# A change to a kernel

A Trainium2 kernel in raw Bass. Each change is traced through the code before it is run; then its result is given, and at the end why.

## The inputs

From the reference program:

~~~python
kernel_name = 'mk_conv_seq_d2_conv_nchw512_101b3e'
~~~

The reference program's inputs, by name, type and shape:

~~~text
x: float32 [8, 512, 32, 32]
L0_conv_gn_w: float32 [512]
L0_conv_gn_b: float32 [512]
L0_conv_qkv_w: float32 [1536, 512]
L0_conv_qkv_b: float32 [1536]
L0_conv_proj_w: float32 [512, 512]
L0_conv_proj_b: float32 [512]
L1_conv_wq: float32 [512, 512]
L1_conv_wk: float32 [512, 512]
L1_conv_wv: float32 [512, 512]
L1_conv_wo: float32 [512, 512]
L1_conv_ln_w: float32 [512]
L1_conv_ln_b: float32 [512]
~~~

## The kernel

This version passes the check below. Parts that the changes do not touch are left out, as marked.

~~~python
from contextlib import ExitStack
from dataclasses import dataclass
import numpy as np
import concourse.bass as bass
from concourse import mybir
ALU = mybir.AluOpType
ACT = mybir.ActivationFunctionType
F32 = mybir.dt.float32
F32R = mybir.dt.float32r
AX_X = mybir.AxisListType.X
P = 128
HALF = 512
BATCH, C, N = 8, 512, 1024
CT = C // P
NT = N // P
HEADS, HD = 8, 64
# ... lines 17 to 26 left out
ALL_HEADS, ALL_PAIRS = BATCH * HEADS, BATCH * PAIRS
STEPS = NT
# ... lines 29 to 31 left out
EPILOGUE = [("o", BATCH - 1, t, i) for t in range(CT) for i in range(2)]
# ... lines 33 to 40 left out
def parts_by_step():
    at = {}
    def put(h, s, u, parts=HALF_UNITS):
        at.setdefault((h, s), []).append((u, parts))
# ... lines 45 to 47 left out
    for g in range(ALL_PAIRS):
# ... lines 49 to 64 left out
        if kind == 2 and b0 + 1 < BATCH:
            put(a, 2, ("g", b0 + 1, 0))
            put(a, 5, ("g", b0 + 1, 1))
    return at
PARTS = parts_by_step()
UNITS = {at: [u for u, parts in us if 1 in parts] for at, us in PARTS.items()}
# ... lines 71 to 75 left out
PIECES = list(dict.fromkeys(piece_of(u) for u in UNIT_ORDER if u[0] in "vkqo" and u[0] != "vt"))
W_SLOTS = 2
# ... lines 78 to 84 left out
def max_tile(h, s):
    if s < AHEAD:
        return h, NT - AHEAD + s
# ... lines 88 to 91 left out
READ_BEHIND = dict(m=8, k=26, q=26, v=12, vt=28, o=26, g=22)
def bank_events():
    events, at, last = [], 0, {}
    def take(e, closed=None):
        if e not in last:
            events.append((e, closed))
        last[e] = at
    for u in PROLOGUE:
        at += 12
        take(u)
    for h in range(ALL_HEADS):
        for s in range(STEPS):
            block = max_tile(h, s)
            at += 7
            if block:
                take(("m", *block, 0), before(h, s))
            for u, parts in PARTS.get((h, s), []):
                at += {"g": 1, "vt": 2}.get(u[0], 6 * len(parts))
                take(u)
            at += 5
            if block:
                take(("m", *block, 1))
    for u in EPILOGUE:
        at += 12
        take(u)
    return events, last
def assign_banks():
    events, end = bank_events()
    until, holder, bank, had = [0] * BANKS, [None] * BANKS, {}, {}
    for e, closed in events:
        open_banks = [i for i in range(BANKS) if closed is None or holder[i] not in UNITS.get(closed, [])]
# ... lines 123 to 132 left out
class FirstLayer:
    ctx: ExitStack
    programs: dict
    shared: dict
    signals: dict
FIRST = []
def attention_layer(nc, x, w_pieces, bias_half, bias_v, bias_o, gn_wb, x1, consts):
# ... lines 140 to 147 left out
    xs = sb("x_tiles", [P, CT, N])
# ... lines 149 to 154 left out
    v1 = sb("v_high", [P, 2, NT, 3, HD], F32R)
    v2 = sb("v_low", [P, 2, NT, 3, HD], F32R)
# ... lines 157 to 164 left out
    mcol = sb("row_max", [P, 2, 2, NT])
    mtop = sb("row_max_top", [P, 2, NT], F32R)
# ... lines 167 to 173 left out
    dcol = sb("den_columns", [P, 2, NT])
    rcol = sb("rec_columns", [P, 2, NT])
# ... lines 176 to 180 left out
    raw2 = xs[:, :, :].rearrange("p c n -> p (c n)").rearrange("p (w m o) -> p w m o", w=2, m=CT)
# ... lines 182 to 207 left out
    bn2 = Count([(b, t, i) for b in range(BATCH) for t in range(CT) for i in range(2)])
    bt = Count([(b, t) for b in range(BATCH) for t in range(CT)])
    gst = Count([(b, w) for b in range(BATCH) for w in ("dev", "mean", "sq", "esum", "var", "ws", "bs")])
    in_turn = []
    for b in range(BATCH):
        in_turn += ([("r", b - 2)] if b > 1 else []) + [("x", b)]
    xin = Count(in_turn + [("r", BATCH - 2), ("r", BATCH - 1)], 16)
    xout = Count(list(range(BATCH)), 16)
# ... lines 216 to 219 left out
    h32 = Count([(0, 0)] + [(b, t) for b in range(1, BATCH) for t in range(CT)])
    def place(w):
# ... lines 222 to 227 left out
        return (xs[:, 2 * i, 0:HALF], xs[:, 2 * i, HALF:N].bitcast(F32R), xs[:, 2 * i + 1, 0:HALF].bitcast(F32R))
    def place_use(w):
        return (w, 1) if w < EARLY else (EARLY + (w - EARLY) % 2, (w - EARLY) // 2 + 1)
    def tensor(pe, then):
        mm = nc.tensor.matmul
        def max_count(h, i, n):
            return (h * NT + i) * 2 + n + 1
        def fill_free(u):
            w = HAD_BANK[u]
            if w is None:
# ... lines 238 to 250 left out
        def project(u, parts):
# ... lines 252 to 254 left out
            slot = m % W_SLOTS
            high, low = (oh, ol) if u[0] == "o" else (hh, hl)
            if 0 in parts:
# ... lines 258 to 260 left out
                else:
                    pe.wait_ge(s_w[slot], 32 * (m // W_SLOTS))
# ... lines 263 to 267 left out
            for c in [2 * part + j for part in parts for j in range(2)]:
# ... lines 269 to 271 left out
                w1, w2 = wh[:, slot, c * P:(c + 1) * P], wl[:, slot, c * P:(c + 1) * P]
                mm(fill[:, :], w1, high[:, c, cols], start=(c == 0), stop=False)
                mm(fill[:, :], w1, low[:, c, cols], start=False, stop=False)
# ... lines 275 to 277 left out
        def turn_v(u):
# ... lines 279 to 281 left out
            for j in range(NT // 2):
# ... lines 283 to 323 left out
        def scores(h, s):
# ... lines 325 to 327 left out
            else:
                pe.wait_ge(s_mx, 2 * (NT - AHEAD))
# ... lines 330 to 397 left out
        def last_output(t, out):
            m = PIECES.index(("o", BATCH - 1, t))
            slot = m % W_SLOTS
            pe.wait_ge(s_w[slot], 32 * (m // W_SLOTS))
            pe.wait_ge(s_ol, ALL_PAIRS)
            pe.wait_ge(s_oh, ALL_PAIRS)
            for i in range(2):
                cols = slice(i * HALF, (i + 1) * HALF)
                for c in range(CT):
                    w1, w2 = wh[:, slot, c * P:(c + 1) * P], wl[:, slot, c * P:(c + 1) * P]
# ... lines 408 to 412 left out
    def scalar(act, then):
        def split_high(w):
            raw, high, _ = place(w)
# ... lines 416 to 467 left out
        def normed_full(b, t):
            act.wait_ge(s_gab, b + 1)
            a, c = gs[:, 6, t:t + 1], gs[:, 7, t:t + 1]
            nc.scalar.activation(xs[:, t, :], xs[:, t, :], ACT.Identity, bias=c, scale=a).then_inc(s_h32, 1)
        def normed_high(b, t):
# ... lines 473 to 478 left out
            nc.scalar.activation(hh[:, t, :], xs[:, t, :], ACT.Copy).then_inc(s_hh, 1)
# ... lines 480 to 489 left out
        def step(h, s):
# ... lines 491 to 497 left out
            if h % HEADS == 5 and b < BATCH and 1 <= s <= 4:
                normed_full(b, s - 1)
            if h % HEADS == 5 and b < BATCH and s >= 5:
                normed_high(b, s - 5)
            if h % HEADS == 6 and b < BATCH and s == 0:
# ... lines 503 to 524 left out
    def vector(dve, then):
        stt, tt = nc.vector.scalar_tensor_tensor, nc.vector.tensor_tensor
        def split_low(w):
            raw, high, low = place(w)
            dve.wait_ge(s_rawh, w + 1)
            tt(low, raw, high.bitcast(F32), ALU.subtract).then_inc(s_rawl, 1)
# ... lines 531 to 534 left out
        def normed_first(t):
            nc.vector.tensor_scalar(xs[:, t, :], xs[:, t, :], gs[:, 6, t:t + 1], gs[:, 7, t:t + 1], ALU.mult,
                                    ALU.add).then_inc(s_f32, 1)
        def reduce_max(h, i, n):
            m = (h * NT + i) * 2 + n
            dve.wait_ge(s_max, m + 1)
            nc.vector.reduce_max(mcol[:, h % 2, n, i:i + 1], max_bank(h, i, n)[:, :], AX_X).then_inc(s_mx, 1)
        def top_of_halves(h, i):
            blocks = slice(4 * i, 4 * i + 4)
            dve.wait_ge(s_mx, (h * NT + 4 * i + 4) * 2)
# ... lines 545 to 580 left out
        def last_residual(t, out):
            dve.wait_ge(s_unit, unit(("o", BATCH - 1, t, 1)))
            dve.wait_ge(s_xin[t], xin(("r", BATCH - 1)))
            stt(out=xs[:, t, :], in0=out, scalar=bo[:, t:t + 1], in1=xs[:, t, :],
                op0=ALU.add, op1=ALU.add).then_inc(s_x1, 2)
        def residual(u):
            _, b, t, i = u
# ... lines 588 to 590 left out
            stt(out=xs[:, t, cols], in0=fill_of(u)[:, :], scalar=bo[:, t:t + 1], in1=xs[:, t, cols],
# ... lines 592 to 623 left out
        def tile_stats(b, t):
# ... lines 625 to 627 left out
            for i in range(2):
                nc.vector.bn_stats(bst[:, i, :], xs[:, t, i * HALF:(i + 1) * HALF]).then_inc(s_bn, 1)
# ... lines 630 to 632 left out
        def normed_low(b, t):
            dve.wait_ge(s_hh, bt((b, t)))
            tt(hl[:, t, :], xs[:, t, :], hh[:, t, :].bitcast(F32), ALU.subtract).then_inc(s_hl, 1)
# ... lines 636 to 643 left out
        def step(h, s):
# ... lines 645 to 660 left out
            if b < BATCH:
# ... lines 662 to 710 left out
        then(dve, lambda: o_low(ALL_PAIRS - 1), last_residual)
    def gpsimd(pool, then):
        def normalise(h):
            a = h % 2
            rows = slice(a * HD, (a + 1) * HD)
            pool.wait_ge(s_rb[a], 16 * (h // 2 + 1))
            pool.wait_ge(s_nd, 2 * h + 2)
            if a == 1:
                pool.wait_ge(s_rstd, min((h + 3) // HEADS + 1, BATCH))
            nc.gpsimd.tensor_tensor(on[rows, :], nd[rows, a, :], on[rows, :], ALU.mult).then_inc(s_on, 1)
# ... lines 721 to 733 left out
        for h in range(1, ALL_HEADS):
            b = h // HEADS + 1
            if h % HEADS == 5 and b < BATCH:
# ... lines 737 to 740 left out
    def sync(sp, early, then, raw4):
# ... lines 742 to 748 left out
        def store_split(w):
            _, high, low = place(w)
# ... lines 751 to 753 left out
            sp.dma_start(to[1], low.bitcast(F32)).then_inc(s_split[place_use(w)[0]], 16)
        def load_piece(m):
            slot = m % W_SLOTS
# ... lines 757 to 763 left out
            sp.dma_start(wh[:, slot, :].bitcast(F32), src[0]).then_inc(s_w[slot], 16)
            sp.dma_start(wl[:, slot, :].bitcast(F32), src[1]).then_inc(s_w[slot], 16)
# ... lines 766 to 796 left out
        def load_x(b, t):
# ... lines 798 to 802 left out
            sp.dma_start(xs[:, t, :], x[b, t * P:(t + 1) * P, :]).then_inc(s_xin[t], 16)
        def load_residual(b, t):
            if b + 1 < BATCH:
# ... lines 806 to 808 left out
            sp.dma_start(xs[:, t, :], x[b, t * P:(t + 1) * P, :]).then_inc(s_xin[t], 16)
        def store(b, t):
            sp.wait_ge(s_x1, oo(("o", b, t, 1)))
            sp.dma_start(x1[b, t * P:(t + 1) * P, :], xs[:, t, :]).then_inc(s_xout[t], 16)
        def after_store(b, t):
            if b + 2 < BATCH:
                load_x(b + 2, t)
        def step(h, s):
# ... lines 817 to 838 left out
            for u in here:
# ... lines 840 to 843 left out
                if u[0] == "o" and u[3] == 0 and u[2] > 0:
                    store(u[1], u[2] - 1)
                if u[0] == "o" and u[3] == 1 and u[2] > 0:
                    after_store(u[1], u[2] - 1)
            if h >= HEADS and h % HEADS == 2 and s == 2:
                store(h // HEADS - 1, CT - 1)
# ... lines 850 to 853 left out
            if h == ALL_HEADS - 3 and s == 0:
                for i in range(2):
                    for c in (2 * i, 2 * i + 1):
                        sp.wait_ge(s_xout[c], xout(BATCH - 2))
                    sp.dma_start(raw2[:, i, :, :], raw4[i]).then_inc(s_raw2, 16)
            if h % HEADS == 6 and s == 2 and h // HEADS + 1 < BATCH:
# ... lines 860 to 883 left out
        for t in range(CT):
            load_residual(BATCH - 1, t)
        rec_to_row(ALL_HEADS - 1)
        then(sp, lambda: rec_to_rows(ALL_HEADS - 1),
             lambda t: load_piece(PIECES.index(("o", BATCH - 1, t)) + W_SLOTS), lambda t: store(BATCH - 1, t))
    def tokens_before(b, c):
        return s_xout[c], xout(b)
    FIRST.append(FirstLayer(
        ctx, dict(tensor=tensor, scalar=scalar, vector=vector, gpsimd=gpsimd, sync=sync),
        dict(tiles=tiles, wv_p=wv_p, wo_p=wo_p),
        dict(s_sc=s_sc, s_p32=s_p32, s_pl=s_pl, s_plu=s_plu, s_mx=s_mx, s_nd=s_nd, s_kql=s_kql, s_vl=s_vl, s_ol=s_ol,
             s_oh=s_oh, s_on=s_on, s_x1=s_x1, s_unit=s_unit, s_mrow=s_mrow, s_raw2l=s_raw2l, s_raw2h=s_raw2h,
             stored=tokens_before, residual_done=lambda t: oo(("o", BATCH - 1, t, 1)),
             units_read=(kq(("q", ALL_PAIRS - 1, 1)), vt(("vt", ALL_PAIRS - 1, 1))),
             turned=unit(("vt", ALL_PAIRS - 1, 1)))))
    places.close()
TOP = 256
RT = TOP // P
LN_EPS = 1e-5
TOP_SCALE = C ** -0.5
CLIP = 80.0
FINITE = 3.4028234663852886e38
# ... lines 906 to 934 stand in the diff
        i = until.index(min(until))
        slot[u], last[u] = i, holder[i]
        until[i], holder[i] = n + HELD.get(u[0], 2), u
    return slot, last
SLOT1, HOLDER1 = tile_slots()
def top_layer(nc, x1, y, raw4, ln_wb, shapes_only, ident):
    first = FIRST.pop()
    mem, told = first.shared, first.signals
    with first.ctx as ctx:
        def sb(name, shape, dt=F32):
            return ctx.enter_context(nc.sbuf_tensor(name, shape, dt))
        def sem(name):
            return ctx.enter_context(nc.semaphore(name))
        def flat(ap):
            return ap.rearrange("p a b -> p (a b)")
        def whole(ap):
            return ap.rearrange("p a b c -> p (a b c)")
        changed = [sb(f"x_changed{i}", [P, RT, C]) for i in range(2)]
        ys, xr = sb("y_tiles", [P, 2, N]), sb("x1_again", [P, 2, N])
        wq, wk = (sb(n, [P, 2, CT, C], F32R) for n in ("wq_parts", "wk_parts"))
        x1_tiles, ww = [], []
        for i in range(2):
# ... lines 957 to 959 left out
        sel, flags = sb("chosen", [P, NT, TOP], F32R), sb("flags", [P, N])
        xsp, lnb = sb("x_chosen_parts", [P, 2, CT, TOP], F32R), sb("ln_weight_bias", [P, 2, C])
        back, xrow = [], []
        for i in range(2):
            back.append(sb(f"x_back{i}", [P, NT // 2, C]))
# ... lines 965 to 981 left out
        imp, impf = sb("importance", [P, 2, NT]), sb("importance_finite", [P, NT], U32)
        cnt, st = sb("counts", [P, 5, NT]), sb("ln_parts", [P, 2, 6])
        mv, rs, sm = sb("ln_mean_var", [P, RT, 2]), sb("ln_rstd", [P, 3, RT]), sb("softmax_small", [P, 4, RT])
        idf, idx, carry = sb("id_full", [P, RT]), sb("id_whole", [P, 3, RT], U32), sb("carry1", [P, 1])
        numb = sb("token_numbers", [P, NT], F32R)
# ... lines 987 to 1005 left out
        ALL = range(BATCH)
        unit = Count([u for u in UNITS1 if u[0] != "o"])
        hi = lo = Count([u for u in UNITS1 if u[0] in SPLIT1])
        im = Count([(k, b) for b in ALL for k in ("probe", "zero", "guard")])
        cn = Count([(k, b) for b in ALL for k in [("c", t) for t in range(NT)] + ["s1", "s2"]])
# ... lines 1011 to 1013 left out
        sf = Count([(k, b) for b in ALL for k in ("scale", "probe", "zero", "guard", "clip", "max", "neg", "recip",
                                                   "norm0", "norm1")])
        def slot(u):
            return ring[:, SLOT1[u], :]
        def second_tensor(pe, last_output):
            mm, tr = nc.tensor.matmul, nc.tensor.transpose
            def free(u):
                w = HOLDER1[u]
                if w is None:
                    if SLOT1[u] < 2:
                        pe.wait_ge(told["s_p32"], TILES)
                    elif SLOT1[u] == 2:
                        pe.wait_ge(told["s_mx"], 2 * NT * ALL_HEADS)
# ... lines 1027 to 1030 left out
                else:
                    b = w[-1]
                    if w[0] == "t":
                        pe.wait_ge(a_sq, NT * b + 2 * w[1] + 2)
# ... lines 1035 to 1038 left out
                    elif w[0] == "rows":
                        pe.wait_ge(d_cnt, cn((("c", NT - 1), b)))
                    elif w[0] == "id":
# ... lines 1042 to 1054 left out
                return slot(u)
            def to_tokens(u):
                _, i, b = u
# ... lines 1058 to 1066 left out
            def turn_back(u):
                _, c, b = u
                out = free(u)
                for n in range(NT):
                    if c == 0 and n % (NT // 2) == 0:
                        pe.wait_ge(s_back[n // (NT // 2)], 16 * (b + 1))
                    done = tr(out[:, n * P:(n + 1) * P], back[n // (NT // 2)][:, n % (NT // 2), c * P:(c + 1) * P],
                              ident[:, :])
                done.then_inc(s_unit, 1)
            def output(u):
                _, t, b = u
# ... lines 1078 to 1090 left out
            def spread_importance(u):
                out = free(u)
                pe.wait_ge(d_imp, im(("guard", u[1])))
                for t in range(NT):
                    done = tr(out[:, t * P:(t + 1) * P], imp[:, 1, t:t + 1].broadcast_to([P, P]), ident[:, :])
                done.then_inc(s_unit, 1)
            def chosen_numbers(u):
# ... lines 1098 to 1100 left out
                for t in range(NT):
                    done = mm(out[:, 0:TOP], numb[:, t:t + 1].broadcast_to([P, P]), sel[:, t, :],
                              start=(t == 0), stop=(t == NT - 1))
# ... lines 1104 to 1123 left out
            def project(u, w):
                out = free(u)
                pe.wait_ge(d_lo, lo(("xs", u[1])))
# ... lines 1127 to 1133 left out
            def top_scores(u):
                out = free(u)
                pe.wait_ge(d_lo, lo(("qt", u[1])))
                pe.wait_ge(d_lo, lo(("kt", u[1])))
# ... lines 1138 to 1151 left out
            def change(u):
# ... lines 1153 to 1155 left out
                pe.wait_ge(d_lo, lo(("at", u[1])))
# ... lines 1157 to 1162 left out
            for i in ROUNDS:
                for u in round_order(i):
# ... lines 1165 to 1169 left out
                    elif kind == "rows":
                        spread_importance(u)
                    elif kind == "id":
# ... lines 1173 to 1175 left out
                    elif kind == "xs":
# ... lines 1177 to 1191 left out
                    elif kind == "qt":
                        pe.wait_ge(d_ln, ln(("q", "b1", b)))
                        to_channels(u, qn)
                    elif kind == "kt":
# ... lines 1196 to 1199 left out
                    elif kind == "at":
# ... lines 1201 to 1203 left out
        def second_scalar(act, last_o_high):
            act_ = nc.scalar.activation
            high_of = dict(xs=flat(xsp[:, 0, :, :]), qt=flat(q_t[:, 0, :, :]), kt=flat(k_t[:, 0, :, :]),
                           at=flat(a_t[:, 0, :, :]))
            def tokens(u):
                _, i, b = u
# ... lines 1210 to 1215 left out
                act_(tok[:, i % 2, :], slot(u), ACT.Copy).then_inc(a_tok, 1)
                for a in range(2):
                    if a == 0:
                        act.wait_ge(a_tok, m + 1)
                    if i == 0 and a == 0 and b > 0:
                        act.wait_ge(d_imp, im(("guard", b - 1)))
                    act_(slot(u)[:, a * C:(a + 1) * C], slot(u)[:, a * C:(a + 1) * C], ACT.Square,
                         accum_out=imp[:, 0, 2 * i + a:2 * i + a + 1]).then_inc(a_sq, 1)
            def turned_back(u):
                _, c, b = u
# ... lines 1226 to 1228 left out
                act_(xf[:, c, :], slot(u), ACT.Copy).then_inc(a_xf, 1)
                act_(xh[:, c, :], slot(u), ACT.Copy).then_inc(a_xh, 1)
            def rows_high(b):
                for r in range(RT):
                    act.wait_ge(s_gath[r], 16 * (b + 1))
                if b > 0:
                    act.wait_ge(s_unit, unit(("u", b - 1)))
                act_(flat(xrow[0][:, :, :]), flat(xsel[:, :, :]), ACT.Copy).then_inc(a_row, 1)
            def weighed(u):
                b = u[1]
                act.wait_ge(s_unit, unit(u))
                if b > 1:
                    for r in range(RT):
                        act.wait_ge(s_scat[r], 16 * (b - 1))
                act_(flat(changed[b % 2][:, :, :]), slot(u), ACT.Copy).then_inc(a_z, 1)
            def high(u):
                to = high_of[u[0]]
                act.wait_ge(s_unit, unit(u))
                act_(to, slot(u)[:, 0:to.shape[1]], ACT.Copy).then_inc(a_hi, 1)
            def exps(b):
                act.wait_ge(d_sm, sf(("neg", b)))
                for r in range(RT):
                    act_(ex[:, r, :], sc[:, r, :], ACT.Exp, bias=sm[:, 0, r:r + 1],
                         accum_out=sm[:, 1, r:r + 1]).then_inc(a_ex, 1)
            def product_high(j):
                act.wait_ge(s_unit, unit(("w", j, 0)))
                act_(ww_row[0][:, j * N:(j + 1) * N], slot(("w", j, 0)), ACT.Copy).then_inc(a_w, 1)
            def weights_high(i):
# ... lines 1257 to 1263 stand in the diff
                        tokens(u)
                    elif u[0] == "w":
                        product_high(u[1])
                        if u[1] == 0:
                            last_o_high()
                        else:
                            weights_high(0)
                            weights_high(1)
                    elif u[0] == "x":
                        turned_back(u)
                    elif u[0] == "u":
                        weighed(u)
                    elif u[0] == "s":
# ... lines 1277 to 1282 stand in the diff
                           qt=[flat(q_t[:, i, :, :]) for i in range(2)], kt=[flat(k_t[:, i, :, :]) for i in range(2)],
                           at=[flat(a_t[:, i, :, :]) for i in range(2)])
            def guard(b):
                dve.wait_ge(a_sq, NT * (b + 1))
                v.tensor_scalar(impf[:, :], imp[:, 0, :], 0.0, 0.0, ALU.mult, ALU.is_equal).then_inc(d_imp, 1)
                v.memset(imp[:, 1, :], 0.0).then_inc(d_imp, 1)
                dve.wait_ge(d_imp, im(("zero", b)))
                v.memset(carry[:, :], 0.0)
                v.copy_predicated(imp[:, 1, :], impf[:, :], imp[:, 0, :]).then_inc(d_imp, 1)
            def count(b, t):
                src = slot(("rows", b))
                if t == 0:
                    dve.wait_ge(s_unit, unit(("rows", b)))
                mine = imp[:, 1, t:t + 1]
                ones = junk[:, t % 2, :]
                if t > 1:
                    dve.wait_ge(d_cnt, cn((("c", t - 2), b)))
                if t > 0:
                    v.tensor_scalar(ones[:, 0:t * P], src[:, 0:t * P], mine, 0.0, ALU.is_ge, ALU.add,
                                    accum_out=cnt[:, 0, t:t + 1])
                v.tensor_scalar(ones[:, t * P:N], src[:, t * P:N], mine, 0.0, ALU.is_gt, ALU.add,
                                accum_out=cnt[:, 1, t:t + 1])
                v.scalar_tensor_tensor(out=equal[:, t % 2, :], in0=src[:, t * P:(t + 1) * P], scalar=mine,
                                       in1=lower[:, :], op0=ALU.is_equal, op1=ALU.mult,
                                       accum_out=cnt[:, 2, t:t + 1]).then_inc(d_cnt, 1)
            def choose(b):
                dve.wait_ge(d_cnt, cn((("c", NT - 1), b)))
                v.tensor_tensor(cnt[:, 3, :], cnt[:, 0, :], cnt[:, 1, :], ALU.add).then_inc(d_cnt, 1)
                dve.wait_ge(d_cnt, cn(("s1", b)))
                v.tensor_tensor(cnt[:, 4, :], cnt[:, 2, :], cnt[:, 3, :], ALU.add).then_inc(d_cnt, 1)
                dve.wait_ge(d_cnt, cn(("s2", b)))
                if b > 0:
                    dve.wait_ge(s_unit, unit(("id", b - 1)))
                for t in range(NT):
                    done = v.tensor_scalar(sel[:, t, :], ranks[:, :], cnt[:, 4, t:t + 1], None, ALU.is_equal)
                done.then_inc(d_sel, 1)
            def numbers(b):
                src = slot(("id", b))
                dve.wait_ge(s_unit, unit(("id", b)))
                for r in range(RT):
                    v.scalar_tensor_tensor(out=junk[:, r, 0:P], in0=src[:, r * P:(r + 1) * P], scalar=1.0,
                                           in1=ident[:, :], op0=ALU.mult, op1=ALU.mult,
                                           accum_out=idf[:, r:r + 1]).then_inc(d_id, 1)
                dve.wait_ge(d_id, ids((1, b)))
                if b > 2:
                    for r in range(RT):
                        dve.wait_ge(s_scat[r], 16 * (b - 2))
                v.tensor_copy(idx[:, b % 3, :], idf[:, :]).then_inc(d_id, 1)
            def rows_low(b):
                dve.wait_ge(a_row, b + 1)
                v.tensor_tensor(flat(xrow[1][:, :, :]), flat(xsel[:, :, :]), flat(xrow[0][:, :, :]).bitcast(F32),
                                ALU.subtract).then_inc(d_row, 1)
            def y_tile(t, b):
                u, m = ("e", t, b), CT * b + t
                dve.wait_ge(s_unit, unit(u))
                dve.wait_ge(s_again[t % 2], 16 * (2 * b + t // 2 + 1))
                if m > 1:
                    dve.wait_ge(s_out[m % 2], 16 * (m // 2))
                else:
                    for c in range(CT):
                        dve.wait_ge(*told["stored"](BATCH - 1, c))
                v.tensor_tensor(ys[:, m % 2, :], slot(u), xr[:, t % 2, :], ALU.add).then_inc(d_y, 1)
            def low(u):
                to = part_of[u[0]]
                dve.wait_ge(a_hi, hi(u))
                v.tensor_tensor(to[1], slot(u)[:, 0:to[0].shape[1]], to[0].bitcast(F32), ALU.subtract
                                ).then_inc(d_lo, 1)
            def layer_norm(w, b):
                src, to = slot((w, b)), qn if w == "q" else kn
                dve.wait_ge(s_unit, unit((w, b)))
                for r in range(RT):
                    v.bn_stats(st[:, r, :], src[:, r * C:(r + 1) * C]).then_inc(d_ln, 1)
                    dve.wait_ge(d_ln, ln((w, f"s{r}", b)))
                    v.memset(carry[:, :], 0.0)
                    v.bn_aggr(mv[:, r, :], st[:, r, :]).then_inc(d_ln, 1)
                dve.wait_ge(d_ln, ln((w, "a1", b)))
                v.tensor_scalar(rs[:, 0, :], mv[:, :, 1], LN_EPS, None, ALU.add).then_inc(d_ln, 1)
                dve.wait_ge(p_pow, 2 * b + "qk".index(w) + 1)
                for r in range(RT):
                    v.scalar_tensor_tensor(out=to[:, r, :], in0=src[:, r * C:(r + 1) * C], scalar=mv[:, r, 0:1],
                                           in1=lnb[:, 0, :], op0=ALU.subtract, op1=ALU.mult).then_inc(d_ln, 1)
                    dve.wait_ge(d_ln, ln((w, f"w{r}", b)))
                    v.scalar_tensor_tensor(out=to[:, r, :], in0=to[:, r, :], scalar=rs[:, 1, r:r + 1],
                                           in1=lnb[:, 1, :], op0=ALU.mult, op1=ALU.add).then_inc(d_ln, 1)
            def softmax_in(b):
                src = slot(("s", b)).rearrange("p (r c) -> p r c", r=RT)[:, :, 0:TOP]
                step = lambda k: dve.wait_ge(d_sm, sf((k, b)))
                dve.wait_ge(s_unit, unit(("s", b)))
                v.tensor_scalar(ex[:, :, :], src, TOP_SCALE, None, ALU.mult).then_inc(d_sm, 1)
                step("scale")
                v.tensor_scalar(fin[:, :, :], ex[:, :, :], 0.0, 0.0, ALU.mult, ALU.is_equal).then_inc(d_sm, 1)
                v.memset(sc[:, :, :], 0.0).then_inc(d_sm, 1)
                step("zero")
                v.memset(carry[:, :], 0.0)
                v.copy_predicated(sc[:, :, :], fin[:, :, :], ex[:, :, :]).then_inc(d_sm, 1)
                step("guard")
                v.tensor_scalar(sc[:, :, :], sc[:, :, :], CLIP, -CLIP, ALU.min, ALU.max).then_inc(d_sm, 1)
                step("clip")
                v.reduce_max(sm[:, 3, :], sc[:, :, :], AX_X).then_inc(d_sm, 1)
                step("max")
                v.tensor_scalar(sm[:, 0, :], sm[:, 3, :], -1.0, None, ALU.mult).then_inc(d_sm, 1)
            def softmax_out(b):
                step = lambda k: dve.wait_ge(d_sm, sf((k, b)))
                dve.wait_ge(a_ex, RT * (b + 1))
                v.reciprocal(sm[:, 2, :], sm[:, 1, :]).then_inc(d_sm, 1)
                step("recip")
                for r in range(RT):
                    v.tensor_scalar(sc[:, r, :], ex[:, r, :], sm[:, 2, r:r + 1], None, ALU.mult).then_inc(d_sm, 1)
            for i in range(2):
                dve.wait_ge(told["s_mrow"][i], 16 * ALL_HEADS)
            v.memset(cnt[:, 0, 0:1], 0.0).then_inc(d_set, 1)
            v.memset(rs[:, 2, :], -0.5).then_inc(d_set, 1)
            dve.wait_ge(s_load_w, 16 * 2)
            v.tensor_scalar(flags[:, 0:P], lower[:, :], 1.0, 0.0, ALU.mult, ALU.add,
                            accum_out=idf[:, 0:1]).then_inc(d_set, 1)
            dve.wait_ge(d_set, 3)
            for t in range(NT):
                done = v.tensor_scalar(numb[:, t:t + 1], idf[:, 0:1], float(t * P), None, ALU.add)
            done.then_inc(d_set, 1)
            def product_low(j):
                src = slot(("w", j, 0))
                dve.wait_ge(s_unit, unit(("w", j, 0)))
                dve.wait_ge(a_w, j + 1)
                v.tensor_tensor(ww_row[1][:, j * N:(j + 1) * N], src, ww_row[0][:, j * N:(j + 1) * N].bitcast(F32),
                                ALU.subtract).then_inc(d_w, 1)
            last_o_low()
            product_low(0)
            guard(0)
            for t in range(2):
                count(0, t)
            product_low(1)
            for t in range(2, NT):
# ... lines 1415 to 1482 stand in the diff
                pool.wait_ge(d_ln, ln((w, "eps", b)))
                nc.gpsimd.tensor_tensor(rs[:, 1, :], rs[:, 0, :], rs[:, 2, :], ALU.pow).then_inc(p_pow, 1)
            def gather(b):
                pool.wait_ge(d_id, ids(("whole", b)))
                for j in range(2):
                    pool.wait_ge(s_tokd[j], 16 * 2 * (b + 1))
                if b > 0:
                    pool.wait_ge(s_unit, unit(("xs", b - 1)))
                    pool.wait_ge(d_row, b)
                else:
                    pool.wait_ge(told["s_oh"], ALL_PAIRS)
                    pool.wait_ge(told["s_ol"], ALL_PAIRS)
                for r in range(RT):
                    nc.gpsimd.indirect_dma_start(xsel[:, r, :], None, xtok[b % 4],
                                                 bass.IndirectOffsetOnAxis(idx[:, b % 3, r:r + 1], 0)
                                                 ).then_inc(s_gath[r], 16)
            def scatter(b):
                pool.wait_ge(a_z, b + 1)
                for r in range(RT):
                    pool.wait_ge(s_gath[r], 16 * (b + 1))
                for r in range(RT):
                    nc.gpsimd.indirect_dma_start(xtok[b % 4], bass.IndirectOffsetOnAxis(idx[:, b % 3, r:r + 1], 0),
                                                 changed[b % 2][:, r, :], None).then_inc(s_scat[r], 16)
            def x_low(b):
                for c in range(CT):
                    pool.wait_ge(a_xf, CT * b + c + 1)
                    pool.wait_ge(a_xh, CT * b + c + 1)
                    nc.gpsimd.tensor_tensor(xl[:, c, :], xf[:, c, :], xh[:, c, :].bitcast(F32),
                                            ALU.subtract).then_inc(p_xl, 1)
            def weights_low(i):
                row = (wq_row, wk_row)[i]
                pool.wait_ge(a_wqk, i + 1)
                nc.gpsimd.tensor_tensor(row[:, CT * C:2 * CT * C], raw_row, row[:, 0:CT * C].bitcast(F32),
                                        ALU.subtract).then_inc(p_wqk, 1)
            pool.wait_ge(d_set, 2)
# ... lines 1518 to 1525 stand in the diff
                    rstd("k", a)
                elif b is not None and i > 0:
                    rstd("q", b)
# ... lines 1529 to 1534 stand in the diff
            for c in range(CT):
                if b > 0:
                    sp.wait_ge(s_unit, unit(("t", CT - 1, b - 1)))
                else:
                    sp.wait_ge(told["s_sc"], (ALL_HEADS - 2) * STEPS)
                sp.wait_ge(*told["stored"](b, c))
                sp.dma_start(x1f[c], x1[b, c * P:(c + 1) * P, :]).then_inc(s_in[c], 16)
        def second_sync_early(sp):
            load(sp, 0)
            sp.wait_ge(told["s_unit"], told["turned"])
            sp.dma_start(ranks[:, :], shapes_only[:, 0:TOP]).then_inc(s_load_w, 16)
            sp.dma_start(lower[:, :], shapes_only[:, TOP:TOP + P]).then_inc(s_load_w, 16)
        def second_sync(sp, last_reciprocals, last_piece, last_store):
            def load_again(b, c):
                n = CT * b + c
                if n > 1:
                    sp.wait_ge(d_y, n - 1)
                else:
                    sp.wait_ge(*told["stored"](BATCH - 1, 2 + n))
                sp.dma_start(xr[:, c % 2, :], x1[b, c * P:(c + 1) * P, :]).then_inc(s_again[c % 2], 16)
            def load_back(b):
                for r in range(RT):
                    sp.wait_ge(s_scat[r], 16 * (b + 1))
                if b > 0:
                    sp.wait_ge(s_unit, unit(("x", CT - 1, b - 1)))
                for i in range(2):
                    sp.dma_start(back[i][:, :, :], xtok[b % 4][i * HALF:(i + 1) * HALF, :].rearrange(
                        "(n p) c -> p n c", p=P)).then_inc(s_back[i], 16)
            def store_tokens(b, i):
                sp.wait_ge(a_tok, CT * b + i + 1)
                if i == 0 and b > 3:
                    for j in range(2):
                        sp.wait_ge(s_back[j], 16 * (b - 3))
                sp.dma_start(xtok[b % 4][2 * i * P:(2 * i + 2) * P, :].rearrange("(a p) c -> p a c", p=P),
                             tok[:, i % 2, :].rearrange("p (a c) -> p a c", a=2)).then_inc(s_tokd[i % 2], 16)
            def store(b, t):
                m = CT * b + t
                sp.wait_ge(d_y, m + 1)
                sp.dma_start(y[b, t * P:(t + 1) * P, :], ys[:, m % 2, :]).then_inc(s_out[m % 2], 16)
            def load_weights(i):
                if i == 0:
                    sp.wait_ge(told["s_on"], ALL_HEADS)
                else:
                    sp.wait_ge(p_wqk, 1)
                sp.dma_start(raw_row, raw4[2 + i].rearrange("p m o -> p (m o)")).then_inc(s_wr, 16)
            last_reciprocals()
            sp.wait_ge(told["s_sc"], TILES)
            sp.dma_start(lnb[:, 0, :], ln_wb[0:1, :].broadcast_to([P, C])).then_inc(s_lnb, 16)
            sp.dma_start(lnb[:, 1, :], ln_wb[1:2, :].broadcast_to([P, C])).then_inc(s_lnb, 16)
            store_tokens(0, 0)
            store_tokens(0, 1)
            load_weights(0)
            store_tokens(0, 2)
            store_tokens(0, 3)
            load(sp, 1)
            last_piece(0)
            load_weights(1)
# ... lines 1592 to 1627 stand in the diff
        block = ctx.enter_context(nc.Block())
        @block.tensor
        def _(pe):
            first.programs["tensor"](pe, second_tensor)
        @block.scalar
        def _(act):
            first.programs["scalar"](act, second_scalar)
        @block.vector
        def _(dve):
            first.programs["vector"](dve, second_vector)
        @block.gpsimd
        def _(pool):
            first.programs["gpsimd"](pool, second_gpsimd)
        @block.sync
        def _(sp):
            first.programs["sync"](sp, second_sync_early, second_sync, raw4)
def make_constants(nc, ctx):
    ident = ctx.enter_context(nc.sbuf_tensor("identity", [P, P], F32))
    gmat = ctx.enter_context(nc.sbuf_tensor("group_mean", [P, P], F32))
    s_const = ctx.enter_context(nc.semaphore("s_const"))
    with nc.Block() as block:
        @block.gpsimd
        def _(pool):
# ... lines 1651 to 1669 left out
def kernel(**inputs):
# ... lines 1671 to 1675 left out
    order = np.arange(P)
    arrays = dict(
        x=np.ascontiguousarray(a["x"].reshape(BATCH, C, N)),
# ... lines 1679 to 1687 left out
        shapes=np.concatenate([np.tile(np.arange(TOP), (P, 1)), order[None, :] < order[:, None]],
# ... lines 1689 to 1692 left out
    out = nc.dram_tensor("out", [BATCH, C, N], F32, kind="ExternalOutput").ap()
    x1 = nc.dram_tensor("x1", [BATCH, C, N], F32).ap()
# ... lines 1695 to 1701 left out
~~~

## The check

Each version is built for the chip and then run in the instruction-level simulator with its race detector on. The run must end, and the outputs must be finite and agree with the reference within bounds. A version can fail by a data race, a semaphore race, a deadlock, NaN or inf, wrong values, a read of memory that it has not written, or a refusal by the build. The simulator fills memory that was never written with NaN and refuses most reads of bytes that still belong to an earlier tile.

## Change 1, to the kernel above

~~~diff
--- before.py
+++ after.py
@@ -906,29 +906,33 @@
 def batch(b):
     return b if 0 <= b < BATCH else None
 def batches_of(i):
-    return [batch(b) for b in (i + 2, i + 1, i, i - 1)]
+    return [batch(b) for b in (i + 3, i + 2, i + 1, i, i - 1)]
 BF16, U32 = mybir.dt.bfloat16, mybir.dt.uint32
 ROUNDS = range(-2, BATCH + 1)
 def round_order(i):
-    t, a, b, c = batches_of(i)
+    n, t, a, b, c = batches_of(i)
     if i == -2:
         order = [("t", 0, t), ("t", 1, t), ("w", 0, t), ("t", 2, t), ("t", 3, t), ("w", 1, t), ("rows", t), ("o", 0, t),
-                 ("o", 1, t), ("id", t)]
+                 ("t", 0, n), ("t", 1, n), ("o", 1, t), ("t", 2, n), ("t", 3, n), ("id", t)]
     elif i == -1:
-        order = [("t", 0, t), ("t", 1, t), ("o", 2, a), ("xs", a), ("t", 2, t), ("t", 3, t), ("q", a), ("rows", t),
-                 ("k", a), ("o", 3, a)]
+        order = [("o", 2, a), ("xs", a), ("q", a), ("rows", t), ("k", a), ("t", 0, n), ("t", 1, n), ("qt", a),
+                 ("t", 2, n), ("t", 3, n), ("kt", a), ("o", 3, a), ("s", a)]
     elif i == 0:
-        order = [("t", 0, t), ("t", 1, t), ("qt", b), ("kt", b), ("t", 2, t), ("t", 3, t), ("id", a), ("rows", t),
-                 ("xs", a), ("s", b), ("at", b), ("u", b), ("id", t)]
+        order = [("at", b), ("id", a), ("u", b), ("rows", t), ("t", 0, n), ("t", 1, n), ("xs", a), ("t", 2, n),
+                 ("t", 3, n)]
+    elif i == 1:
+        order = [("q", b), ("k", b), ("x", 0, c), ("x", 1, c), ("qt", b), ("kt", b), ("x", 2, c), ("x", 3, c), ("s", b),
+                 ("e", 0, c), ("id", a), ("rows", t), ("t", 0, n), ("t", 1, n), ("e", 1, c), ("at", b), ("xs", a),
+                 ("t", 2, n), ("t", 3, n), ("e", 2, c), ("u", b), ("id", t), ("e", 3, c)]
     else:
-        order = [("q", b), ("t", 0, t), ("t", 1, t), ("k", b), ("t", 2, t), ("t", 3, t), ("x", 0, c), ("x", 1, c),
-                 ("qt", b), ("kt", b), ("rows", t), ("x", 2, c), ("x", 3, c), ("xs", a), ("s", b), ("e", 0, c),
-                 ("e", 1, c), ("at", b), ("e", 2, c), ("u", b), ("id", t), ("e", 3, c)]
+        order = [("rows", t), ("q", b), ("k", b), ("x", 0, c), ("x", 1, c), ("qt", b), ("kt", b), ("x", 2, c),
+                 ("x", 3, c), ("xs", a), ("s", b), ("e", 0, c), ("t", 0, n), ("t", 1, n), ("e", 1, c), ("at", b),
+                 ("t", 2, n), ("t", 3, n), ("e", 2, c), ("u", b), ("id", t), ("e", 3, c)]
     return [u for u in order if u[-1] is not None]
 SPLIT1 = ("qt", "kt", "at", "xs")
 UNITS1 = [u for i in ROUNDS for u in round_order(i)]
 SLOTS1 = 4
-HELD = dict(t=3, w=3, rows=12, q=4, k=4, s=3, x=3)
+HELD = dict(t=3, w=3, rows=20, o=8, e=5, q=4, k=4, s=3, x=3)
 def tile_slots():
     until, holder, slot, last = [1, 2, 3, 0], [None] * SLOTS1, {}, {}
     for n, u in enumerate(UNITS1):
@@ -1257,7 +1261,7 @@
                 act.wait_ge(s_wr, 16 * (i + 1))
                 act_((wq_row, wk_row)[i][:, 0:CT * C], raw_row, ACT.Copy).then_inc(a_wqk, 1)
             for i in ROUNDS:
-                if 0 <= i < BATCH:
+                if 0 < i < BATCH:
                     rows_high(i)
                 for u in round_order(i):
                     if u[0] == "t":
@@ -1277,6 +1281,8 @@
                         exps(u[1])
                     elif u[0] in SPLIT1:
                         high(u)
+                        if u == ("xs", 0):
+                            rows_high(0)
         def second_vector(dve, last_o_low, last_residual):
             v = nc.vector
             part_of = dict(xs=[flat(xsp[:, i, :, :]) for i in range(2)],
@@ -1415,68 +1421,97 @@
                 count(0, t)
             choose(0)
             last_residual(0, slot(("o", 0, 0)))
+            numbers(0)
             last_residual(1, slot(("o", 1, 0)))
-            numbers(0)
-            last_residual(2, slot(("o", 2, 0)))
+            guard(1)
             low(("xs", 0))
-            guard(1)
+            rows_low(0)
             dve.wait_ge(s_lnb, 16 * 2)
             layer_norm("q", 0)
-            for t in range(4):
+            for t in range(2):
                 count(1, t)
             layer_norm("k", 0)
+            last_residual(2, slot(("o", 2, 0)))
+            low(("qt", 0))
+            low(("kt", 0))
+            for t in range(2, 5):
+                count(1, t)
+            softmax_in(0)
+            count(1, 5)
             last_residual(3, slot(("o", 3, 0)))
-            for t in range(4, NT):
-                count(1, t)
+            softmax_out(0)
+            count(1, 6)
+            low(("at", 0))
+            count(1, 7)
             choose(1)
-            for i in ROUNDS[2:]:
-                t, a, b, c = batches_of(i)
-                if a is not None and i > 0:
+            numbers(1)
+            guard(2)
+            for t in range(3):
+                count(2, t)
+            low(("xs", 1))
+            layer_norm("q", 1)
+            for t in range(3, 5):
+                count(2, t)
+            layer_norm("k", 1)
+            low(("qt", 1))
+            low(("kt", 1))
+            rows_low(1)
+            for t in range(5, NT):
+                count(2, t)
+            softmax_in(1)
+            choose(2)
+            softmax_out(1)
+            numbers(2)
+            guard(3)
+            y_tile(0, 0)
+            for t in range(3):
+                count(3, t)
+            low(("at", 1))
+            y_tile(1, 0)
+            low(("xs", 2))
+            for t in range(3, NT):
+                count(3, t)
+            choose(3)
+            y_tile(2, 0)
+            for i in ROUNDS[4:]:
+                _, t, a, b, c = batches_of(i)
+                if a is not None:
                     numbers(a)
                 if b is not None:
                     rows_low(b)
-                if i > 1:
-                    y_tile(3, c - 1)
-                if i == 0:
-                    low(("qt", b))
-                    low(("kt", b))
-                    numbers(a)
-                if b is not None and i > 0:
-                    layer_norm("q", b)
-                if b is not None and i > 0:
-                    layer_norm("k", b)
                 if t is not None:
                     guard(t)
-                if b is not None and i > 0:
+                y_tile(3, c - 1)
+                if t is not None:
+                    for n in range(2):
+                        count(t, n)
+                if b is not None:
+                    layer_norm("q", b)
+                    layer_norm("k", b)
                     low(("qt", b))
                     low(("kt", b))
                 if t is not None:
-                    for n in range(2):
+                    for n in range(2, 4):
                         count(t, n)
                 if a is not None:
                     low(("xs", a))
                 if b is not None:
                     softmax_in(b)
                 if t is not None:
-                    for n in range(2, 4):
-                        count(t, n)
+                    count(t, 4)
                 if b is not None:
                     softmax_out(b)
-                if c is not None:
-                    y_tile(0, c)
+                y_tile(0, c)
                 if t is not None:
-                    for n in range(4, 6):
-                        count(t, n)
+                    count(t, 5)
                 if b is not None:
                     low(("at", b))
-                if c is not None:
-                    y_tile(1, c)
+                y_tile(1, c)
                 if t is not None:
                     for n in range(6, NT):
                         count(t, n)
                     choose(t)
-                if c is not None:
-                    y_tile(2, c)
+                y_tile(2, c)
             y_tile(3, BATCH - 1)
         def second_gpsimd(pool):
             def rstd(w, b):
@@ -1518,8 +1553,8 @@
             weights_low(0)
             weights_low(1)
             for i in ROUNDS:
-                _, a, b, c = batches_of(i)
-                if a is not None:
+                _, _, a, b, c = batches_of(i)
+                if a is not None and i != 1:
                     gather(a)
                 if i == -1:
                     rstd("q", a)
@@ -1529,6 +1564,8 @@
                     rstd("k", b)
                 if c is not None:
                     x_low(c)
+                if i == 1:
+                    gather(a)
                 if b is not None:
                     scatter(b)
         def load(sp, b):
@@ -1592,36 +1629,40 @@
             last_piece(1)
             store_tokens(1, 0)
             store_tokens(1, 1)
-            for t in range(2):
-                last_store(t)
+            last_store(0)
             store_tokens(1, 2)
             store_tokens(1, 3)
             load(sp, 2)
+            last_store(1)
+            for t in range(CT):
+                store_tokens(2, t)
+            load(sp, 3)
             last_store(2)
             last_store(3)
-            for i in ROUNDS[2:]:
-                t, a, b, c = batches_of(i)
-                if c is not None:
-                    load_back(c)
+            for t in range(CT):
+                store_tokens(3, t)
+            load(sp, 4)
+            for i in ROUNDS[3:]:
+                n, _, _, _, c = batches_of(i)
+                load_back(c)
                 if i > 1:
                     store(c - 1, 3)
-                if t is not None:
-                    store_tokens(t, 0)
-                    store_tokens(t, 1)
-                if c is not None:
-                    load_again(c, 0)
-                    load_again(c, 1)
-                if t is not None:
-                    store_tokens(t, 2)
-                    store_tokens(t, 3)
-                    if t + 1 < BATCH:
-                        load(sp, t + 1)
-                if c is not None:
-                    store(c, 0)
-                    load_again(c, 2)
-                    store(c, 1)
-                    load_again(c, 3)
-                    store(c, 2)
+                load_again(c, 0)
+                load_again(c, 1)
+                if n is not None:
+                    store_tokens(n, 0)
+                store(c, 0)
+                load_again(c, 2)
+                if n is not None:
+                    store_tokens(n, 1)
+                store(c, 1)
+                load_again(c, 3)
+                if n is not None:
+                    store_tokens(n, 2)
+                    store_tokens(n, 3)
+                    if n + 1 < BATCH:
+                        load(sp, n + 1)
+                store(c, 2)
             store(BATCH - 1, 3)
             for i in range(2):
                 sp.wait_ge(s_out[i], 16 * 2 * BATCH)
~~~

### Trace

1. The hunks, in order.
 - `batches_of` returns five values, with `n = i + 3` added. `round_order` is rewritten so that the `t` tiles run one batch further ahead, and `HELD` changes (`rows=20, o=8, e=5`). PSUM ring slots and their holders are therefore reassigned.
 - Scalar: `rows_high(0)` moves to just after `high(("xs", 0))`.
 - Vector: batches 0 to 3 are partly unrolled, and the loop starts at `ROUNDS[4:]`.
 - Pool: new unpacking, and in round 1 the gather follows `x_low`.
 - Sync: `store_tokens`, `load` and `last_store` are interleaved anew, and the loop starts at `ROUNDS[3:]`.

2. Unpacking. Vector uses `_, t, a, b, c`, Pool `_, _, a, b, c`, Sync `n, _, _, _, c`; all have five names. For i=-1, Pool gets a=0 and b=c=None. Sync i=1..8 gives n=4..7 and then None, and `n + 1 < BATCH` bounds the load. These agree.

3. Unit order. Round -2 is t00 t10 w0 t20 t30 w1 rows0 o0 t01 t11 o1 t21 t31 id0 (0 to 13). Round -1 is o2 xs0 q0 rows1 k0 t02 t12 qt0 t22 t32 kt0 o3 s0 (14 to 26). Round 0 is at0 id1 u0 rows2 t03 t13 xs1 t23 t33 (27 to 35). Round 1 starts with q1 at 36 and ends with e3 of batch 0 at 58.

4. Ring slots by `tile_slots`, from `until = [1, 2, 3, 0]`. The slots are t00→3, t10→0, w0→1, t20→2, t30→3, w1→0, rows0→1 (until 26), o0→2, t01→3, t11→0, o1→3, t21, t31, id0 and o2→0, xs0→2 after o0, q0→2, rows1→3 after o1, k0→2, t02→0 after o2, qt0→2 after k0, t32→2 after qt0, kt0→0, o3→0 after kt0, s0→1 after rows0, at0→2, id1→1 after s0, u0→2 after at0, rows2→1 after id1, t13→0 after o3, xs1→2, t33→2 after xs1, and k1→3 after rows1. Each PE unit waits for its holder's readers, so every one of these is a possible cycle.

5. Does o2 as holder of t02 close a cycle? t02 needs `last_residual(2, …)`. Vector issues that after `layer_norm("k", 0)`, and k0 is unit 18, before t02 at 19. The preceding `rows_low(0)` needs `a_row` 1, which Scalar gives right after `high(("xs", 0))`, before any t02 work. `count(1, 0..1)` needs rows1 (17), whose holder o1 is released by `last_residual(1, …)`, issued before `guard(1)`. There is no cycle.

6. o3, s0 and at0. o3 waits for `low(("kt", 0))`, issued before `count(1, 2)`. s0 waits for rows0's counts, finished long before. `softmax_in(0)` waits for s0 and precedes `last_residual(3, …)`, but s0 sits in slot 1 and needs nothing from that residual. id1 waits on `choose(1)`, which follows `low(("at", 0))`; at0 precedes id1 on PE. rows2 needs `numbers(1)` and `guard(2)`, issued consecutively. This chain closes.

7. Sync around the start. `last_piece(1)` needs o1 on PE, at unit 10 after t01 and t11, whose x1 comes from the earlier `load(sp, 1)`. t21's token tile needs `store_tokens(1, 0)`, which follows; o1 does not need t21. `last_store(1)` needs `numbers(0)`, hence id0, hence t31, whose token buffer is freed by `store_tokens(1, 1)`, already issued. `store_tokens(2, …)` follows o1's residual, and `load(sp, 3)` waits t(3,2), reached without o3. `last_store(3)` precedes `store_tokens(3, 0)`, and o3's residual does not depend on batch 3's tokens. It runs.

8. Round 1. x00→2 after t33, x10→0 after q1, qt1→2, kt1→3, s1→3, e00→0, id2→2 after x30, rows3→3 after s1, t04→2 after id2, t14→0 after e00, e10→1 after rows2, at1→2, xs2→0 after t14, e20→1 after e10. t14 needs `y_tile(0, 0)`, issued before `low(("at", 1))`. xs2 needs `gather(2)`, which needs `numbers(2)`; id2 needs `choose(2)`, issued before `softmax_out(1)`. Pool's `x_low(0)` before `gather(2)` serves e00, which precedes id2; the reverse order would have trapped Pool. No cycle appears.

9. Tokens in Sync round 1: `store_tokens(4, 0)` waits `s_back` 16, given by `load_back(0)` just above. Tile t24 needs that store, and t34 needs `store_tokens(4, 1)`, issued after `store(0, 0)` (d_y 1) and before `store(0, 1)`. This suits Vector's y order.

10. A middle round, i=2: rows4→0 after id3, q2→1 after e20, k2→2 after e30, xs3→3 after rows3, t05→3 after xs3, at2→1 after e01, u2→3 after e11, id4→0 after rows4. `numbers(3)`, `guard(4)` and `y_tile(3, 0)` all precede the layer norms. `y_tile(0, 1)` precedes `low(("at", 2))`. In the last round only x and e units remain, followed by `y_tile(3, BATCH - 1)`.

11. Are semaphore counts still in increment order? `lo` follows UNITS1: xs0 qt0 kt0 at0 xs1 qt1 kt1 at1 xs2, then qt kt xs at. Vector issues exactly that, and Scalar walks UNITS1 itself. d_y runs 0, 1, 2 and then 3 at the next round's start. d_cnt, d_imp and d_id advance batch by batch.

12. Buffer reuse. `imp[:, 1, :]` is rewritten by `guard(b)` only after all of `count(b-1)`, which waited for the rows unit. `imp[:, 0]` is protected by `act.wait_ge(d_imp, im(("guard", b - 1)))`. `xsel` is refilled after `pool.wait_ge(d_row, b)` and the xs unit; `rows_low` waits on `a_row`, so both readers are covered. `xrow[0]` waits for u(b-1). `xsp` is rewritten after q and k on PE (xs2 at 52, k1 at 37). `idx` has three slots with the `s_scat` wait, and `xtok` four with `16 * (b - 3)`, exactly `load_back(b-4)`. `cnt` and `junk` reuse follows `numbers(b-1)`.

13. First-layer memory. qt0 and kt0 are now split before o3, and `rows_low(0)` runs before o2's residual. Would `q_t`, `k_t` or `xrow` share bytes with anything that `last_output` reads (`oh`, `ol`, `wh`, `wl`)? `back` plus `xrow` is 2048 + 1024 words, the same 3072 as `v_high` or `v_low`, which suggests dead value tiles. The placement lines of `q_t` and `k_t` are left out, so this stays undecided. `ys` and `xr` keep the `told["stored"]` waits.

14. Weighing. No cycle, count mismatch or unordered reuse was found in the printed lines. The waits inside the omitted parts of `free` for an `o` holder and in `tokens` are not shown. The riskiest new access is t02 written into o2's slot, released by `last_residual(2, …)` placed after `layer_norm("k", 0)`. The remaining risk is a race through hidden aliasing, or a missed cycle. The forecast is that the version passes.

Verdict before the run: it passes the check (chance of passing: 72 in 100).

### Result

The version passed the check.

## Why change 1 passed

A near version deadlocked:

~~~text
DeadlockException: Deadlock detected!
simulate(): machine quiescent with 7 timeline(s) still parked — deadlock:
  Core 0: PE waits for DVE, DVE waits for ACT, ACT waits for PE.
  Core 0: PE is stuck at I-14764 (EventSemaphore, just before kernel.py:1091): d_cnt (Sem186) is 46 and must be >= 48. DVE I-26916 (TensorScalarPtr, kernel.py:1311) would add 1, but comes 5 instructions after I-26908, where DVE is stuck; 33 more instructions would add to it.
  Core 0: DVE is stuck at I-26908 (TensorTensor, kernel.py:1354): a_hi (Sem179) is 12 and must be >= 13. ACT I-20822 (Activation, kernel.py:1251) would add 1, but ACT is stuck at it; 19 more instructions would add to it.
[cut]
~~~

From that version to this one:

~~~diff
--- before.py
+++ after.py
@@ -933,5 +933,5 @@
 UNITS1 = [u for i in ROUNDS for u in round_order(i)]
 SLOTS1 = 4
-HELD = dict(t=3, w=3, rows=14, o=8, e=4, q=4, k=4, s=3, x=3)
+HELD = dict(t=3, w=3, rows=20, o=8, e=5, q=4, k=4, s=3, x=3)
 def tile_slots():
     until, holder, slot, last = [1, 2, 3, 0], [None] * SLOTS1, {}, {}
~~~

The place most likely to break is the ring slot of `("rows", 4)`. In round 2 Vector issues `low(("at", b))` before the loop that runs `count(t, 6)` and `count(t, 7)`, while `free` makes the next user of a rows slot wait for `cn((("c", NT - 1), b))`. That is a rule of the code. So no PE unit up to at2 may take that slot.

With `HELD = dict(t=3, w=3, rows=20, o=8, e=5, …)`, rows4 is unit 59 and holds slot 0 until 79. `("e", 1, 1)`, unit 73, takes slot 3 after t05, at2 (74) takes slot 1, and slot 0 goes to id4 (79). Steps 6 and 8 take id1 and id2 to wait for their own `choose`, on a line left out here; if id4 does the same, waiting for rows4's counts costs it nothing more.

The near version had `rows=14` and `e=4`. Recounted, rows4 then held slot 0 only until 73, and `("e", 1, 1)` took it. The message fits: `d_cnt` "is 46 and must be >= 48" is six counts of batch 4 (40 + 6) against all eight. `a_hi` 13 is at2, the thirteenth split. PE waits for Vector's counts, Vector for Scalar's at2, Scalar for PE. The message does not print the unit's name; the slot count gives it. Either changed number alone was not run.

On a chip. No chip run of this version is shown, and a pass in the simulator leaves that open.

The trace in hindsight. Step 10 comes nearest the cause: "id4→0 after rows4" and "at2→1 after e01" are right on recount. It leaves out e11's holder (t05, slot 3) and never sets the late counts 6 and 7 against `low(("at", 2))`. The pass was therefore reached without naming the `HELD` values as what prevents the cycle, and step 14 ranked t02 in o2's slot as riskiest instead.

Step 7 on `last_piece(1)`, step 8 on what e00 needs from `x_low(0)`, and step 13 on placement rested on left-out lines. The result settles, for the simulator, step 13's aliasing doubt and step 14's doubts about `free` and `tokens`.

To carry over. When hold lengths steer a slot allocator and the consumer's order also moves, recompute which unit inherits each long-held slot. Check that no unit the consumer needs before its final read comes at or after the inheriting unit in the producer's order.
